# A change to a kernel

A Trainium2 kernel in raw Bass. Each change is traced through the code before it is run; then its result is given, and at the end why.

## The inputs

From the reference program:

~~~python
kernel_name = 'mk_xattn_ffn_d2_seqx_r8_39a107'
~~~

The reference program's inputs, by name, type and shape:

~~~text
x: float32 [64, 64, 256]
ctx_1024: float32 [64, 64, 128]
fside_BxSx2_0: float32 [64, 64, 2]
L0_xattn_Wq: float32 [256, 256]
L0_xattn_Wkv: float32 [128, 512]
L0_xattn_Wout: float32 [256, 256]
L0_xattn_bout: float32 [256]
L0_ffn_w_r: float32 [256]
L0_ffn_b_r: float32 []
L0_ffn_w1: float32 [256, 1024]
L0_ffn_b1: float32 [1024]
L0_ffn_w2: float32 [1024, 256]
L0_ffn_b2: float32 [256]
L1_xattn_Wq: float32 [256, 256]
L1_xattn_bq: float32 [256]
L1_xattn_Wk: float32 [128, 256]
L1_xattn_bk: float32 [256]
L1_xattn_Wv: float32 [128, 256]
L1_xattn_bv: float32 [256]
L1_xattn_Wkv_dca: float32 [128, 512]
L1_xattn_bkv_dca: float32 [512]
L1_xattn_qn_w: float32 [16]
L1_xattn_qn_b: float32 [16]
L1_xattn_kn_w: float32 [16]
L1_xattn_kn_b: float32 [16]
L1_xattn_kn_dca_w: float32 [16]
L1_xattn_kn_dca_b: float32 [16]
L1_xattn_Wo: float32 [256, 256]
L1_xattn_bo: float32 [256]
L1_ffn_gate_w: float32 [64, 256]
L1_ffn_wg: float32 [64, 256, 96]
L1_ffn_wu: float32 [64, 256, 96]
L1_ffn_wd: float32 [64, 96, 256]
~~~

## The kernel

This version passes the check below. Parts that the changes do not touch are left out, as marked.

~~~python
from contextlib import ExitStack
import numpy as np
import concourse.bass as bass
import concourse.mybir as mybir
F32 = mybir.dt.float32
U32 = mybir.dt.uint32
ALU = mybir.AluOpType
ACT = mybir.ActivationFunctionType
AX = mybir.AxisListType
P = 128
B, S, D = 64, 64, 256
C = 128
T = B * S
NT = T // P
KC = D // P
# ... lines 16 to 26 left out
FC = F // P
KEEP = S // 2
NQ = NT // 2
H1, HD1 = 16, 16
DCA = 16
MAIN = S - DCA
HR1 = H1 // KC // 2
NHP1 = H1 // 2
VW1 = 2 * 2 * HD1 + 4
HEAD_EPS = 1e-6
E, TOPK, I, CAP = 64, 8, 96, 64
# ... lines 38 to 43 stand in the diff
        step(n, n // 2, n % 2, [0 <= n - k < tiles for k in range(depth)])
    for n in range(first):
        peeled(n)
    with eng.Fori(first // 2, tiles // 2) as i:
        for u in range(2):
            step(2 * i + u, i, u, [True] * depth)
    for n in range(tiles, tiles + depth - 1):
        peeled(n)
def later(t, n):
    return not isinstance(t, int) or t >= n
def tile_of(buf, t):
    return buf[:, t, :] if isinstance(t, int) else buf[:, bass.ds(t, 1), :].rearrange("p a d -> p (a d)")
def column_of(buf, t):
    return buf[:, t:t + 1] if isinstance(t, int) else buf[:, bass.ds(t, 1)]
# ... lines 58 to 61 left out
def row_statistics(dve, k, done):
    mean_e, mean_o = k.raw[:, :, 1], k.raw[:, :, 4]
    dve.tensor_tensor(k.mean2[:, :], mean_e, mean_o, ALU.add).then_inc(done, 1)
    dve.tensor_tensor(k.apart[:, :], mean_e, mean_o, ALU.subtract).then_inc(done, 1)
    dve.tensor_tensor(k.square[:, :], k.raw[:, :, 2], k.raw[:, :, 5], ALU.add).then_inc(done, 1)
    dve.wait_ge(done, 2)
    dve.scalar_tensor_tensor(out=k.spread2[:, :], in0=k.apart[:, :], scalar=0.25, in1=k.apart[:, :],
                             op0=ALU.mult, op1=ALU.mult).then_inc(done, 1)
    dve.wait_ge(done, 4)
    dve.scalar_tensor_tensor(out=k.var[:, :], in0=k.square[:, :], scalar=1.0 / D, in1=k.spread2[:, :],
                             op0=ALU.mult, op1=ALU.add).then_inc(done, 1)
# ... lines 73 to 77 left out
def row_shifts(dve, k, scale_done, shift_done):
    dve.wait_ge(scale_done, 1)
    dve.scalar_tensor_tensor(out=k.nmr[:, :], in0=k.mean2[:, :], scalar=-0.5, in1=k.rstd[:, :],
                             op0=ALU.mult, op1=ALU.mult).then_inc(shift_done, 1)
# ... lines 82 to 84 left out
class Scope:
    def __init__(self, nc, stack):
        self.nc, self.stack = nc, stack
        self.signals = []
    def sb(self, name, shape, dt=F32):
        return self.stack.enter_context(self.nc.sbuf_tensor(name, shape, dt))
# ... lines 91 to 96 left out
def first_attention(nc, ins, k, bank):
    with ExitStack() as stack:
# ... lines 99 to 134 left out
        b_turn, b_q, b_k, b_v, b_s, b_pr, b_o = bank(0), bank(1), bank(2), bank(3), [bank(4), bank(5)], bank(6), bank(7)
# ... lines 136 to 147 left out
        block = inner.enter_context(nc.Block())
        @block.sync
        def _(sp):
            for dst, src in consts:
                sp.dma_start(dst, src).then_inc(a_const, 16)
            def load(t, i, u):
                if later(t, 2):
                    sp.wait_ge(ctx_in[u], 16 * i)
                    sp.wait_ge(a_v, t - 1)
                    sp.wait_ge(a_k, t - 1)
                sp.dma_start(ctx_t[:, u, :], ins["ctx_t"][:, bass.ds(t * P, P)]).then_inc(ctx_in[u], 16)
            for c, part_in in enumerate(x_in):
                part = slice(c * NT // len(x_in), (c + 1) * NT // len(x_in))
                sp.dma_start(k.xres[:, part, :], x_rows[:, part, :]).then_inc(part_in, 16)
            load(0, 0, 0)
            load(1, 0, 1)
            for dst, src in weights:
                sp.dma_start(dst, src).then_inc(a_weights, 16)
            with sp.Fori(1, NT // 2) as i:
                for u in range(2):
                    load(2 * i + u, i, u)
        @block.gpsimd
        def _(pool):
            for dst, src in k.later_loads:
                pool.dma_start(dst, src).then_inc(k.loaded, 16)
# ... lines 173 to 180 left out
            def step(n, i, u, on):
                if on[0]:
                    t = n
                    pool.wait_ge(a_xn, t + 1)
                    pool.tensor_tensor(tile_of(k.xres, t), tile_of(k.xres, t), bo[:, :], ALU.add).then_inc(a_bias, 1)
                    pool.wait_ge(a_krot, t + 1)
                    if later(t, 2):
                        pool.wait_ge(a_s, G0 * (t - 1))
                    for g in range(G0):
                        pool.tensor_tensor(k_bd[:, u, g, :, :], spread(k_rot[:, u, g, :], HG0),
                                           stretch(head_mask[:, :], S), ALU.mult).then_inc(a_kbd, 1)
            pipelined(pool, step, NT, 4)
        @block.tensor
        def _(pe):
# ... lines 195 to 299 left out
        def _(act):
# ... lines 301 to 345 left out
        def _(dve):
# ... lines 347 to 372 left out
            def step(n, i, u, on):
# ... lines 374 to 416 left out
                if on[0]:
# ... lines 418 to 421 left out
                    for b in range(2):
                        rows = slice(64 * b, 64 * b + 64)
# ... lines 424 to 440 left out
def kept_feed_forward(nc, ins, k, bank):
    with ExitStack() as stack:
# ... lines 443 to 451 left out
        hid = z.sb("f_hid", [P, 2, FC, P])
# ... lines 453 to 460 left out
        b_row, b_xs, b_pick, b_h, b_y, b_back = bank(0), bank(1), bank(2), [bank(3), bank(4)], bank(5), bank(6)
        inner = stack.enter_context(ExitStack())
        block = inner.enter_context(nc.Block())
        @block.gpsimd
        def _(pool):
            pool.memset(pick[:, :, :, :], 0.0).then_inc(f_fill, 1)
            pool.wait_ge(k.loaded, 16 * len(k.later_loads))
            heads = k.wcen[:, :].rearrange("p (h d) -> p h d", d=HD1)
            src, width, done = heads, HD1 // 2, 0
            while width:
                dst = k.wcen_sum[:, 0:6 * H1 * width].rearrange("p (h d) -> p h d", d=width)
                if done:
                    pool.wait_ge(f_centre, done)
                pool.tensor_tensor(dst, src[:, :, 0:width], src[:, :, width:2 * width], ALU.add).then_inc(f_centre, 1)
                src, width, done = dst, width // 2, done + 1
            pool.wait_ge(f_centre, done)
            means = k.wcen_sum[:, 0:6 * H1]
            pool.tensor_scalar(means, means, -1.0 / HD1, None, ALU.mult).then_inc(f_centre, 1)
            pool.wait_ge(f_centre, done + 1)
            pool.tensor_tensor(heads, heads, stretch(means, HD1), ALU.add).then_inc(f_centre, 1)
            pool.wait_ge(f_centre, done + 2)
        @block.tensor
        def _(pe):
            pe.wait_ge(k.loaded, 16 * len(k.later_loads))
            def step(n, i, u, on):
# ... lines 486 to 501 left out
                if on[1]:
                    pe.wait_ge(f_xsTc, m + 1)
                    for c in range(FC):
                        if c % 4 == 0 and later(m, 1):
                            pe.wait_ge(f_gelu, FC * (m - 1) + c + 4)
                        for d in range(KC):
                            mm = pe.matmul(b_h[c // 4][:, (c % 4) * P:(c % 4 + 1) * P], k.w1[:, d, c * P:(c + 1) * P],
                                           xs_t[:, v, d, :], start=(d == 0), stop=(d == KC - 1))
                        mm.then_inc(f_h, 1)
                if on[0]:
# ... lines 512 to 514 left out
                    for j in range(2):
                        pe.wait_ge(f_pick_done, 2 * q + j + 1)
                        for c in range(KC):
                            mm = pe.matmul(b_xs[:, c * P + j * 64:c * P + j * 64 + 64], xn[:, u, j, c * P:(c + 1) * P],
                                           pick[:, u, j, j * 64:j * 64 + 64], start=True, stop=True)
                    mm.then_inc(f_xsT, 1)
                    for j in range(2):
                        mm = pe.transpose(b_pick[:, j * P:(j + 1) * P], pick[:, u, j, :], k.ident[:, :])
                    mm.then_inc(f_pickT, 1)
                if on[1]:
                    if later(m, 1):
                        pe.wait_ge(f_ys_done, m)
                    for c in range(FC):
                        pe.wait_ge(f_gelu, FC * m + c + 1)
                        mm = pe.matmul(b_y[:, 0:D], hid[:, v, c, :], k.w2[:, c, :], start=(c == 0), stop=(c == FC - 1))
# ... lines 530 to 532 left out
        def _(act):
# ... lines 534 to 559 left out
        def _(dve):
# ... lines 561 to 564 left out
            def step(n, i, u, on):
# ... lines 566 to 587 left out
                if on[0]:
                    for j in range(2):
                        t = 2 * q + j
                        row, own = b_row[:, j * P:(j + 1) * P], score[:, u, j:j + 1]
# ... lines 592 to 623 left out
def second_attention(nc, ins, k, bank):
    with ExitStack() as stack:
# ... lines 626 to 643 left out
        halves = z.sb("g_halves", [P, 2, NHP1, 4, HD1])
# ... lines 645 to 659 left out
        b_turn, b_qk, b_v, b_pr = bank(0), bank(1), bank(2), bank(3)
# ... lines 661 to 664 left out
        block = inner.enter_context(nc.Block())
        @block.sync
        def _(sp):
            sp.wait_ge(g_fill, 2)
            def load(dst, done, used, t, i, u):
                if later(t, 2):
                    sp.wait_ge(done[u], 32 * i)
                    sp.wait_ge(used, t - 1)
                rows = ins["ctx_t"][:, bass.ds(t * P, P)].rearrange("c (b s) -> c b s", b=2)
                for kind, cols, _ in kinds:
                    sp.dma_start(dst[:, u, kind, :].rearrange("c (b s) -> c b s", b=2)[:, :, cols],
                                 rows[:, :, cols]).then_inc(done[u], 16)
            def both(t, i, u):
                load(keys_in, keys_done, g_qkp, t, i, u)
                load(vals_in, vals_done, g_v, t, i, u)
            both(0, 0, 0)
            both(1, 0, 1)
            with sp.Fori(1, NT // 2) as i:
                for u in range(2):
                    both(2 * i + u, i, u)
        @block.gpsimd
        def _(pool):
# ... lines 687 to 694 left out
            for h in range(2):
                rows = slice(64 * h, 64 * h + 64)
# ... lines 697 to 727 left out
        def _(pe):
# ... lines 729 to 738 left out
            def scores(a, u):
                for c in range(KC):
                    for r in range(2):
                        rows = slice(64 * r, 64 * r + 64)
# ... lines 743 to 834 left out
        def _(act):
# ... lines 836 to 839 left out
            def step(n, i, u, on):
# ... lines 841 to 885 left out
                if on[2]:
# ... lines 887 to 889 left out
                    for h in range(2):
                        rows = slice(64 * h, 64 * h + 64)
# ... lines 892 to 895 left out
        def _(dve):
# ... lines 897 to 901 left out
            def step(n, i, u, on):
                t, tk, a, w, f = n, n - 1, n - 2, n - 3, n - 4
                v = 1 - u
                if on[0]:
                    if later(t, 2):
                        dve.wait_ge(g_xnT, t - 1)
                    dve.tensor_scalar(xn[:, u, :], tile_of(k.xres, t), column_of(k.rstd, t), column_of(k.nmr, t),
                                      ALU.mult, ALU.add).then_inc(g_xn_s, 1)
                if on[1]:
                    dve.wait_ge(g_sq_s, tk + 1)
                    dve.tensor_reduce(var[:, v, :], sq[:, v, :].rearrange("p (h d) -> p h d", d=HD1), AX.X, ALU.add).then_inc(g_var_s, 1)
# ... lines 913 to 918 left out
                if on[1]:
# ... lines 920 to 922 left out
                    dve.tensor_tensor(hat[:, v, :].rearrange("p (h d) -> p h d", d=HD1), qk[:, v, :].rearrange("p (h d) -> p h d", d=HD1),
                                      stretch(hrstd[:, v, :], HD1), ALU.mult).then_inc(g_hat_s, 1)
                if on[2]:
                    if later(a, 2):
                        dve.wait_ge(g_prT, 2 * a - 2)
                    for kind, cols, count in kinds:
                        dve.wait_ge(g_top_s, 2 * a + kind + 1)
                        dve.tensor_tensor(su[:, :, cols], sc[:, :, cols], stretch(top[:, kind, :], count), ALU.subtract).then_inc(g_sub_s, 1)
                if on[4]:
                    dve.wait_ge(g_out, f + 1)
                    dve.wait_ge(g_bias, f + 1)
                    dve.tensor_tensor(tile_of(k.xres, f), b_turn[:, D:2 * D], tile_of(k.xres, f), ALU.add).then_inc(g_x3, 1)
# ... lines 935 to 941 left out
                if on[3]:
# ... lines 943 to 945 left out
                    dve.tensor_tensor(halves[:, v, :, :, :],
                                      o3[:, :, 0:4 * HD1].rearrange("p n (w d) -> p n w d", d=HD1),
                                      rcp[:, :, :].rearrange("p n (w a) -> p n w a", a=1).to_broadcast([P, NHP1, 4, HD1]),
                                      ALU.mult).then_inc(g_div, 1)
                if on[0]:
# ... lines 951 to 953 left out
                    dve.tensor_tensor(qk[:, u, :], b_qk[:, :], k.wcen[:, 4 * D:6 * D], ALU.add).then_inc(g_qk_s, 1)
# ... lines 955 to 958 left out
def route(nc, ins, k, bank, out, table):
    with ExitStack() as stack:
# ... lines 961 to 978 left out
        b_turn, b_log, b_vals = bank(0), [bank(1), bank(2)], bank(3)
# ... lines 980 to 984 left out
        block = inner.enter_context(nc.Block())
        @block.sync
        def _(sp):
            sp.dma_start(out[0:T, :].rearrange("(t p) d -> p t d", p=P), k.xres[:, :, :]).then_inc(r_x3, 16)
            sp.wait_ge(r_fill, 1)
            sp.dma_start(out[T:T + P, :], zero[:, 0:D]).then_inc(r_pad, 16)
            sp.dma_start(table[T:T + P, :], zero[:, :]).then_inc(r_pad, 16)
            def step(n, i, u, on):
                if on[1]:
                    m, v, t = n - 1, 1 - u, tile_at(i, u, 1)
                    sp.wait_ge(r_w, m + 1)
                    sp.dma_start(table[bass.ds(t * P, P), :], row[:, v, :]).then_inc(row_out[v], 16)
            pipelined(sp, step, NT, 2)
            for v in range(2):
                sp.wait_ge(row_out[v], 16 * (NT // 2))
            sp.wait_ge(r_pad, 32)
            sp.wait_ge(r_x3, 16)
        @block.gpsimd
        def _(pool):
            pool.memset(zero[:, :], 0.0).then_inc(r_fill, 1)
        @block.tensor
        def _(pe):
            def step(n, i, u, on):
                if on[2] and u == 1:
                    pe.wait_ge(r_vals_s, n - 1)
                    if later(n - 2, 2):
                        pe.wait_ge(r_found, i - 1)
                    pe.transpose(b_vals[:, 0:P], vals[:, :], k.ident[:, :]).then_inc(r_valsT, 1)
                if on[0]:
                    pe.wait_ge(r_xn, n + 1)
                    if later(n, 1):
                        pe.wait_ge(r_xnTc, n)
                    for c in range(KC):
                        m = pe.transpose(b_turn[:, c * P:(c + 1) * P], row[:, u, c * P:(c + 1) * P], k.ident[:, :])
                    m.then_inc(r_xnT, 1)
                    pe.wait_ge(r_xnTc, n + 1)
                    if later(n, 2):
                        pe.wait_ge(r_marked_s, n - 1)
                        pe.wait_ge(r_ex_s, n - 1)
                    for c in range(KC):
                        m = pe.matmul(b_log[u][:, 0:E], xn_t[:, u, c, :], k.gate[:, c, :], start=(c == 0), stop=(c == KC - 1))
                    m.then_inc(r_log, 1)
            pipelined(pe, step, NT, 3)
        @block.scalar
        def _(act):
            row_scales(act, k, r_stats, r_rowln, r_rowrstd)
            def step(n, i, u, on):
                if on[1]:
                    m, v = n - 1, 1 - u
                    act.wait_ge(r_neg_s, m + 1)
                    act.wait_ge(r_marked_s, m + 1)
                    if later(m, 2):
                        act.wait_ge(r_chosen_s, m - 1)
                    act.activation(ex[:, v, :], b_log[v][:, 0:E], ACT.Exp, bias=neg[:, v:v + 1]).then_inc(r_ex_s, 1)
                if on[2] and u == 1:
                    act.wait_ge(r_valsT, i)
                    act.activation(k.found[:, bass.ds((i - 1) * P, P)], b_vals[:, 0:P], ACT.Copy).then_inc(r_found, 1)
                if on[0]:
                    act.wait_ge(r_xnT, n + 1)
                    if later(n, 2):
                        act.wait_ge(r_log, n - 1)
                    act.activation(xn_t[:, u, :, :].rearrange("p c q -> p (c q)"), b_turn[:, 0:D], ACT.Copy).then_inc(r_xnTc, 1)
            pipelined(act, step, NT, 3)
        @block.vector
        def _(dve):
            row_statistics(dve, k, r_stats)
            row_shifts(dve, k, r_rowrstd, r_rownmr)
            def step(n, i, u, on):
                if on[1]:
                    dve.wait_ge(r_log, n)
                if on[0]:
# ... lines 1056 to 1059 left out
                    dve.tensor_scalar(row[:, u, 0:D], tile_of(k.xres, t), column_of(k.rstd, t), column_of(k.nmr, t),
                                      ALU.mult, ALU.add).then_inc(r_xn, 1)
                if on[1]:
                    m, v, t = n - 1, 1 - u, tile_at(i, u, 1)
                    dve.max(best[:, v, :], b_log[v][:, 0:E]).then_inc(r_best_s, 1)
# ... lines 1065 to 1067 left out
                    dve.tensor_scalar(neg[:, v:v + 1], best[:, v, 0:1], -1.0, None, ALU.mult).then_inc(r_neg_s, 1)
                    dve.match_replace(marked[:, v, :], best[:, v, :], b_log[v][:, 0:E], TAKEN).then_inc(r_marked_s, 1)
# ... lines 1070 to 1072 left out
                    dve.tensor_scalar(vals[:, E * v:E * v + E], marked[:, v, :], TAKEN, column_of(k.countdown, t),
                                      ALU.is_equal, ALU.mult).then_inc(r_vals_s, 1)
                    dve.wait_ge(r_ex_s, m + 1)
                    dve.scalar_tensor_tensor(out=chosen[:, v, :], in0=marked[:, v, :], scalar=TAKEN, in1=ex[:, v, :],
                                             op0=ALU.is_equal, op1=ALU.mult, accum_out=total[:, v:v + 1]).then_inc(r_chosen_s, 1)
                    dve.wait_ge(r_chosen_s, m + 1)
                    dve.reciprocal(share[:, v:v + 1], total[:, v:v + 1]).then_inc(r_share_s, 1)
                    dve.wait_ge(r_share_s, m + 1)
                    dve.tensor_scalar(row[:, v, D:ROW], chosen[:, v, :], share[:, v:v + 1], None, ALU.mult).then_inc(r_w, 1)
# ... lines 1082 to 1087 stand in the diff
        best = z.sb("s_best", [P, CAP])
        best_t = z.sb("s_best_t", [CAP, P])
        both = z.sb("s_both", [E, P])
        first = z.sb("s_first", [E, 2, CAP])
        value = z.sb("s_value", [P, NP_E])
        empty, name = z.sb("s_empty", [P, NP_E]), z.sb("s_name", [P, NP_E])
        (s_max, s_rep, s_turn, s_turnc, s_back, s_backc, s_max2, s_rep2, s_dup, s_last, s_value_s, s_empty_s,
         s_name_s, s_token, s_move
# ... lines 1096 to 1098 left out
        rounds = CAP // 8
        inner = stack.enter_context(ExitStack())
        block = inner.enter_context(nc.Block())
        def first_of(dve, found, best, max_done, rep_done):
            for r in range(rounds):
                if r:
                    dve.wait_ge(rep_done, r)
                dve.max(best[:, 8 * r:8 * r + 8], found).then_inc(max_done, 1)
# ... lines 1107 to 1112 stand in the diff
            dve.wait_ge(s_backc, 1)
            first_of(dve, both[:, :], first[:, 0, :], s_max2, s_rep2)
            dve.wait_ge(s_max2, rounds)
            dve.tensor_copy(first[:, 1, :], first[:, 0, :]).then_inc(s_dup, 1)
            dve.wait_ge(s_last, 1)
            for h in range(2):
                rows = slice(64 * h, 64 * h + 64)
                dve.tensor_copy(value[rows, :], bank(2)[rows, 0:E].rearrange("p (j e) -> p j e", e=2)[:, :, h]).then_inc(s_value_s, 1)
            dve.wait_ge(s_value_s, 2)
            dve.tensor_scalar(empty[:, :], value[:, :], 0.0, k.row_number[:, 0:1], ALU.is_equal, ALU.mult).then_inc(s_empty_s, 1)
            dve.tensor_scalar(name[:, :], value[:, :], -1.0, float(T), ALU.mult, ALU.add).then_inc(s_name_s, 1)
            dve.wait_ge(s_empty_s, 1)
            dve.wait_ge(s_name_s, 1)
            dve.tensor_tensor(k.token[:, :], empty[:, :], name[:, :], ALU.add).then_inc(s_token, 1)
            dve.wait_ge(s_token, 1)
            dve.tensor_scalar(k.move[:, :], k.token[:, :], -1.0, k.spare_row[:, 0:1], ALU.mult, ALU.add).then_inc(s_move, 1)
            dve.wait_ge(s_move, 1)
        @block.tensor
        def _(pe):
            pe.wait_ge(s_max, rounds)
            pe.transpose(bank(0)[0:CAP, 0:P], best[:, :], k.ident[:, :]).then_inc(s_turn, 1)
            pe.wait_ge(s_turnc, 1)
            for h in range(2):
                m = pe.transpose(bank(1)[0:E, h * CAP:(h + 1) * CAP], best_t[:, h * E:(h + 1) * E], k.ident[0:CAP, 0:CAP])
            m.then_inc(s_back, 1)
            pe.wait_ge(s_dup, 1)
            pe.transpose(bank(2)[:, 0:E], first[:, :, :].rearrange("e a c -> e (a c)"), k.ident[0:E, 0:E]).then_inc(s_last, 1)
        @block.scalar
        def _(act):
            act.wait_ge(s_turn, 1)
            act.activation(best_t[:, :], bank(0)[0:CAP, 0:P], ACT.Copy).then_inc(s_turnc, 1)
            act.wait_ge(s_back, 1)
            act.activation(both[:, :], bank(1)[0:E, 0:P], ACT.Copy).then_inc(s_backc, 1)
        inner.close()
        z.end()
# ... lines 1148 to 1327 stand in the diff
    return vector.rearrange("(a d) -> a d", a=1).to_broadcast([rows, vector.shape[0]])
def program(nc, ins, out, table):
    with ExitStack() as stack:
        z = Scope(nc, stack)
        psum = stack.enter_context(nc.psum_tensor("bank", [P, 8 * BANK], F32))
        def bank(first, count=1):
            return psum[:, first * BANK:(first + count) * BANK]
        k = Shared()
# ... lines 1336 to 1340 left out
        k.ident = z.sb("ident", [P, P])
        k.ln_eps = z.sb("ln_eps", [P, 1])
        k.loaded = stack.enter_context(nc.semaphore("loaded"))
# ... lines 1344 to 1346 left out
        k.same, k.earlier, k.slot = z.sb("same", [P, P]), z.sb("earlier", [P, P]), z.sb("slot", [P, 2 * KEEP])
# ... lines 1348 to 1367 left out
            (k.norms[:, :], ins["head_norms"]), (k.kind[:, :], ins["key_kind"]), (k.head_mask1[:, :], ins["head_mask1"])]
        k.gate = z.sb("gate", [P, KC, E])
        k.countdown = z.sb("countdown", [P, NT])
        k.row_number, k.spare_row, k.second = z.sb("row_number", [P, 1]), z.sb("spare_row", [P, 1]), z.sb("second", [P, 1])
        k.token, k.move = z.sb("token", [P, NP_E]), z.sb("move", [P, NP_E])
        k.later_loads += [
            (k.gate[:, :, :], ins["gate_t"].rearrange("(c p) e -> p c e", p=P)), (k.countdown[:, :], ins["countdown"]),
            (k.row_number[:, :], ins["row_number"]), (k.spare_row[:, :], ins["spare_row"]), (k.second[:, :], ins["second"])]
# ... lines 1376 to 1381 stand in the diff
            fill_slots(nc, ins, k, bank)
        experts(nc, ins, k, bank, out, table)
def shape_constants():
    p = np.arange(P)
    d = p % HD0
    freq = (ROPE_BASE ** (-np.arange(2, dtype=np.float32) / 2)).astype(np.float32)
    freq4 = np.zeros((4, P), np.float32)
    freq4[2 * (p // 64) + d // 4, p] = freq[(d % 4) // 2]
    same = (p[:, None] // S == p // S).astype(np.float32)
    kept = np.arange(2 * KEEP)
    return {
        "ident": np.eye(P, dtype=np.float32),
# ... lines 1394 to 1410 left out
def lay_out(a):
    laid = {n: v for n, v in a.items() if n not in ("ctx_1024", "fside_BxSx2_0", "L0_ffn_b_r", "L0_ffn_b1")}
# ... lines 1413 to 1415 left out
    laid["wk_swapped"] = swap_pairs(a["L0_xattn_Wkv"][:, 0:D])
    laid["ffn_b1_columns"] = np.ascontiguousarray(a["L0_ffn_b1"].reshape(FC, P).T)
    laid["ffn_b_r"] = a["L0_ffn_b_r"].reshape(1)
    for part, left, right in (("w", "L1_xattn_Wk", "L1_xattn_Wv"), ("b", "L1_xattn_bk", "L1_xattn_bv")):
        both = np.concatenate([np.asarray(laid.pop(left)), np.asarray(laid.pop(right))], axis=-1)
        heads = both.reshape(both.shape[:-1] + (H1, 2, HD1))
        for n, name in enumerate(("main_k_", "main_v_")):
            laid[name + part] = np.ascontiguousarray(heads[..., n, :]).reshape(both.shape[:-1] + (D,))
    laid["main_v_w"] = by_parity(laid["main_v_w"])
    laid["dca_v_w"] = by_parity(laid["L1_xattn_Wkv_dca"][:, D:2 * D])
    laid["value_bias_columns"] = np.ascontiguousarray(
        np.concatenate([laid.pop("main_v_b").reshape(KC, P), laid["L1_xattn_bkv_dca"][D:2 * D].reshape(KC, P)]).T)
# ... lines 1428 to 1433 stand in the diff
    from concourse import bacc
    from concourse.bass_utils import run_bass_kernel_spmd
    nc = bacc.Bacc("TRN2", target_bir_lowering=False, num_devices=1)
    laid = lay_out({n: np.asarray(v) for n, v in inputs.items()})
    arrays = {f"in_{n}": np.ascontiguousarray(v) for n, v in laid.items()}
    ins = {n: nc.dram_tensor(f"in_{n}", v.shape, mybir.dt.from_np(v.dtype), kind="ExternalInput").ap()
           for n, v in laid.items()}
    out = nc.dram_tensor("out", [T + P, D], F32, kind="ExternalOutput").ap()
    table = nc.dram_tensor("table", [T + P, ROW], F32, kind="Internal").ap()
    program(nc, ins, out, table)
    r = run_bass_kernel_spmd(nc, [arrays], core_ids=[0])
    return r.results[0]["out"][0:T].reshape(B, S, D)
~~~

## The check

Each version is built for the chip and then run in the instruction-level simulator with its race detector on. The run must end, and the outputs must be finite and agree with the reference within bounds. A version can fail by a data race, a semaphore race, a deadlock, NaN or inf, wrong values, a read of memory that it has not written, or a refusal by the build. The simulator fills memory that was never written with NaN and refuses most reads of bytes that still belong to an earlier tile.

## Change 1, to the kernel above

~~~diff
--- before.py
+++ after.py
@@ -38,6 +38,9 @@
 NP_E = E // 2
 ROW = D + E
 TAKEN = -3.0e38
+NB_E = NP_E // 2
+RING_E = 8
+GOT_E = 4
 def pipelined(eng, step, tiles, depth):
     first = depth + depth % 2
     def peeled(n):
@@ -1082,6 +1085,12 @@
             pipelined(dve, step, NT, 3)
         inner.close()
         z.end()
+def load_experts(sp, ins, k, n):
+    wide, down = 4 * KC * 2 * I, 4 * D
+    sp.dma_start(k.w_gu[:, n % RING_E, :, :, :].rearrange("p e c i -> p (e c i)"),
+                 ins["experts_in"][:, n * wide:(n + 1) * wide]).then_inc(k.w_in[n % RING_E], 16)
+    sp.dma_start(k.w_d[:, n % RING_E, :, :].rearrange("i e d -> i (e d)"),
+                 ins["experts_out"][:, n * down:(n + 1) * down]).then_inc(k.w_in[n % RING_E], 16)
 def fill_slots(nc, ins, k, bank):
     with ExitStack() as stack:
         z = Scope(nc, stack)
@@ -1107,6 +1116,10 @@
                 if r < rounds - 1:
                     dve.wait_ge(max_done, r + 1)
                     dve.match_replace(found, best[:, 8 * r:8 * r + 8], found, 0.0).then_inc(rep_done, 1)
+        @block.sync
+        def _(sp):
+            for n in range(RING_E):
+                load_experts(sp, ins, k, n)
         @block.vector
         def _(dve):
             first_of(dve, k.found[:, :], best, s_max, s_rep)
@@ -1148,180 +1161,170 @@
 def experts(nc, ins, k, bank, out, table):
     with ExitStack() as stack:
         z = Scope(nc, stack)
-        w_g, w_u = z.sb("e_w_g", [P, 2, 2, KC, I]), z.sb("e_w_u", [P, 2, 2, KC, I])
-        w_d = z.sb("e_w_d", [I, 2, 2, D])
-        tok = z.sb("e_tok", [P, 2])
-        idx = z.sb("e_idx", [P, 2], U32)
-        to = z.sb("e_to", [P, 2], U32)
-        got = z.sb("e_got", [P, 2, ROW])
-        got_t = z.sb("e_got_t", [P, 2, KC, P])
-        twin = z.sb("e_twin", [P, 2, P])
-        count, again = z.sb("e_count", [P, 2]), z.sb("e_again", [P, 2])
-        wcol = z.sb("e_wcol", [P, 2])
-        act_g = z.sb("e_act_g", [I, 2, P])
-        hid = z.sb("e_hid", [I, 2, P])
-        part = z.sb("e_part", [P, 2, D])
-        add = z.sb("e_add", [P, 2, D])
-        pace = z.sb("e_pace", [P, 3])
-        (e_w0, e_w1, e_tok_s, e_idx_s, e_got0, e_got1, e_row, e_twin_s, e_again_s, e_to_s, e_gotT, e_gotTc,
-         e_gu, e_silu, e_hid_s, e_y, e_wcol_s, e_part_s, e_sum, e_add_s, e_added, e_pace_fill, e_pace_get,
-         e_pace_add
+        idx = z.sb("e_idx", [P, NP_E], U32)
+        to = z.sb("e_to", [P, NB_E, 2], U32)
+        got = z.sb("e_got", [P, GOT_E, 2, ROW])
+        got_t = z.sb("e_got_t", [P, 2, 2, KC, P])
+        twin = z.sb("e_twin", [P, 2, 2, P])
+        count, again = z.sb("e_count", [P, 2, 2]), z.sb("e_again", [P, 2, 2])
+        shift = z.sb("e_shift", [P, 2, 2])
+        act_g = z.sb("e_act_g", [P, 2, 2, I])
+        hid = z.sb("e_hid", [P, 2, 2, I])
+        hid_t = z.sb("e_hid_t", [I, 2, 2, P])
+        part = z.sb("e_part", [P, 2, 2, D])
+        add = z.sb("e_add", [P, 2, 2, D])
+        (e_idx_s, e_got0, e_got1, e_got2, e_got3, e_gotT, e_gotTc, e_row, e_twin_s, e_again_s, e_shift_s, e_to_s,
+         e_gu, e_silu, e_hid_s, e_hidT, e_hidTc, e_y, e_part_s, e_sum, e_add_s, e_added
          ) = z.sems(
-             "e_w0 e_w1 e_tok_s e_idx_s e_got0 e_got1 e_row e_twin_s e_again_s e_to_s e_gotT e_gotTc e_gu e_silu "
-             "e_hid_s e_y e_wcol_s e_part_s e_sum e_add_s e_added e_pace_fill e_pace_get e_pace_add")
-        w_in, got_in = [e_w0, e_w1], [e_got0, e_got1]
-        b_row, b_turn, b_gu, b_y, b_sum = bank(0), bank(1), [bank(2), bank(3)], bank(4), bank(5)
+             "e_idx_s e_got0 e_got1 e_got2 e_got3 e_gotT e_gotTc e_row e_twin_s e_again_s e_shift_s e_to_s "
+             "e_gu e_silu e_hid_s e_hidT e_hidTc e_y e_part_s e_sum e_add_s e_added")
+        got_in = [e_got0, e_got1, e_got2, e_got3]
+        b_turn, b_row, b_gu, b_hid, b_y, b_sum = bank(0), bank(1), [bank(2), bank(3)], bank(4), bank(5), bank(6)
+        halves = [slice(0, CAP), slice(CAP, P)]
         inner = stack.enter_context(ExitStack())
         block = inner.enter_context(nc.Block())
         @block.sync
         def _(sp):
-            def load(j, i, u):
-                if later(j, 2):
-                    sp.wait_ge(w_in[u], 48 * i)
-                    sp.wait_ge(e_y, j - 1)
-                for dst, name in ((w_g, "L1_ffn_wg"), (w_u, "L1_ffn_wu")):
-                    sp.dma_start(dst[:, u, :, :, :].rearrange("p e c i -> p (e c) i"),
-                                 ins[name].rearrange("e (c p) i -> p (e c) i", p=P)[:, bass.ds(2 * KC * j, 2 * KC), :]
-                                 ).then_inc(w_in[u], 16)
-                sp.dma_start(w_d[:, u, :, :], ins["L1_ffn_wd"].rearrange("e i d -> i e d")[:, bass.ds(2 * j, 2), :]).then_inc(w_in[u], 16)
-            load(0, 0, 0)
-            load(1, 0, 1)
-            with sp.Fori(1, NP_E // 2) as i:
-                for u in range(2):
-                    load(2 * i + u, i, u)
+            for n in range(RING_E, NB_E):
+                sp.wait_ge(e_gu, n - RING_E + 1)
+                sp.wait_ge(e_y, n - RING_E + 1)
+                load_experts(sp, ins, k, n)
         @block.gpsimd
         def _(pool):
-            pool.memset(pace[:, :], 0.0).then_inc(e_pace_fill, 1)
-            pool.wait_ge(e_pace_fill, 1)
-            def step(n, i, u, on):
-                if on[0]:
-                    if later(n, 1):
-                        pool.wait_ge(e_pace_get, n)
-                    if later(n, 2):
-                        pool.wait_ge(e_gotT, n - 1)
-                        pool.wait_ge(e_wcol_s, 2 * (n - 1))
-                    pool.wait_ge(e_idx_s, n + 1)
-                    pool.tensor_tensor(pace[:, 0:1], pace[:, 2:3], pace[:, 2:3], ALU.add).then_inc(e_pace_get, 1)
-                    pool.indirect_dma_start(out=got[:, u, :], out_offset=None, in_=table[:, :],
-                                            in_offset=bass.IndirectOffsetOnAxis(ap=idx[:, u:u + 1], axis=0)).then_inc(got_in[u], 16)
-                if on[2]:
-                    j = n - 2
-                    if later(j, 1):
-                        pool.wait_ge(e_pace_add, j)
-                        pool.wait_ge(e_added, 16 * j)
-                    pool.wait_ge(e_add_s, j + 1)
-                    pool.tensor_tensor(pace[:, 1:2], pace[:, 2:3], pace[:, 2:3], ALU.add).then_inc(e_pace_add, 1)
-                    pool.indirect_dma_start(out=out[:, :], out_offset=bass.IndirectOffsetOnAxis(ap=to[:, u:u + 1], axis=0),
-                                            in_=add[:, u, :], in_offset=None, compute_op=ALU.add).then_inc(e_added, 16)
-            pipelined(pool, step, NP_E, 3)
-            pool.wait_ge(e_added, 16 * NP_E)
+            def gather(n, p):
+                if n >= GOT_E:
+                    pool.wait_ge(e_gotT, n - GOT_E + 1)
+                    pool.wait_ge(e_hid_s, 4 * (n - GOT_E + 1))
+                pool.indirect_dma_start(out=got[:, n % GOT_E, p, :], out_offset=None, in_=table[:, :],
+                                        in_offset=bass.IndirectOffsetOnAxis(ap=idx[:, 2 * n + p:2 * n + p + 1], axis=0)
+                                        ).then_inc(got_in[n % GOT_E], 16)
+            pool.wait_ge(e_idx_s, 1)
+            for n in range(GOT_E - 1):
+                for p in range(2):
+                    gather(n, p)
+            for n in range(NB_E):
+                pool.wait_ge(e_to_s, n + 1)
+                pool.wait_ge(e_add_s, n + 1)
+                for p in range(2):
+                    if n or p:
+                        pool.wait_ge(e_added, 16 * (2 * n + p))
+                    pool.indirect_dma_start(out=out[:, :], out_offset=bass.IndirectOffsetOnAxis(ap=to[:, n, p:p + 1], axis=0),
+                                            in_=add[:, n % 2, p, :], in_offset=None, compute_op=ALU.add).then_inc(e_added, 16)
+                    if n + GOT_E - 1 < NB_E:
+                        gather(n + GOT_E - 1, p)
+            pool.wait_ge(e_added, 32 * NB_E)
         @block.tensor
         def _(pe):
-            def step(n, i, u, on):
-                v = 1 - u
-                if on[2]:
-                    j = n - 2
-                    pe.wait_ge(e_part_s, j + 1)
-                    if later(j, 1):
-                        pe.wait_ge(e_add_s, j)
-                    pe.matmul(b_sum[:, 0:D], twin[:, u, :], part[:, u, :], start=True, stop=True).then_inc(e_sum, 1)
-                if on[0]:
-                    pe.wait_ge(e_tok_s, n + 1)
-                    if later(n, 1):
-                        pe.wait_ge(e_twin_s, n)
-                    pe.transpose(b_row[:, 0:P], tok[:, u:u + 1].to_broadcast([P, P]), k.ident[:, :]).then_inc(e_row, 1)
-                if on[1]:
-                    j = n - 1
-                    pe.wait_ge(got_in[v], 16 * (i + u))
-                    if later(j, 1):
-                        pe.wait_ge(e_gotTc, j)
-                    for c in range(KC):
-                        m = pe.transpose(b_turn[:, c * P:(c + 1) * P], got[:, v, c * P:(c + 1) * P], k.ident[:, :])
-                    m.then_inc(e_gotT, 1)
-                    pe.wait_ge(e_gotTc, j + 1)
-                    pe.wait_ge(w_in[v], 48 * (i + u))
-                    if later(j, 2):
-                        pe.wait_ge(e_hid_s, j - 1)
-                    for w, o in ((w_g, 0), (w_u, P)):
+            for n in range(NB_E + 1):
+                v, w, m = n % 2, (n - 1) % 2, n - 1
+                if n < NB_E:
+                    pe.wait_ge(got_in[n % GOT_E], 32 * (n // GOT_E + 1))
+                    if n:
+                        pe.wait_ge(e_gotTc, n)
+                    for p in range(2):
+                        for c in range(KC):
+                            mm = pe.transpose(b_turn[:, (p * KC + c) * P:(p * KC + c + 1) * P],
+                                              got[:, n % GOT_E, p, c * P:(c + 1) * P], k.ident[:, :])
+                    mm.then_inc(e_gotT, 1)
+                    if n:
+                        pe.wait_ge(e_twin_s, 2 * n)
+                    for p in range(2):
+                        mm = pe.transpose(b_row[:, p * P:(p + 1) * P], k.token[:, 2 * n + p:2 * n + p + 1].to_broadcast([P, P]),
+                                          k.ident[:, :])
+                    mm.then_inc(e_row, 1)
+                if n:
+                    pe.wait_ge(e_hidTc, n)
+                    if n >= 2:
+                        pe.wait_ge(e_part_s, n - 1)
+                    for p in range(2):
                         for e in range(2):
-                            for c in range(KC):
-                                m = pe.matmul(b_gu[v][0:I, o + e * CAP:o + (e + 1) * CAP], w[:, v, e, c, :],
-                                              got_t[:, v, c, e * CAP:(e + 1) * CAP], start=(c == 0), stop=(c == KC - 1))
-                    m.then_inc(e_gu, 1)
-                    pe.wait_ge(e_hid_s, j + 1)
-                    if later(j, 1):
-                        pe.wait_ge(e_part_s, j)
-                    for e in range(2):
-                        m = pe.matmul(b_y[e * CAP:(e + 1) * CAP, 0:D], hid[:, v, e * CAP:(e + 1) * CAP], w_d[:, v, e, :],
-                                      start=True, stop=True)
-                    m.then_inc(e_y, 1)
-            pipelined(pe, step, NP_E, 3)
+                            mm = pe.matmul(b_y[halves[e], p * D:(p + 1) * D], hid_t[:, w, p, halves[e]],
+                                           k.w_d[:, m % RING_E, 2 * p + e, :], start=True, stop=True)
+                    mm.then_inc(e_y, 1)
+                if n < NB_E:
+                    pe.wait_ge(e_gotTc, n + 1)
+                    pe.wait_ge(k.w_in[n % RING_E], 32 * (n // RING_E + 1))
+                    if n >= 2:
+                        pe.wait_ge(e_hid_s, 4 * (n - 1))
+                    for p in range(2):
+                        for c in range(KC):
+                            for e in range(2):
+                                mm = pe.matmul(b_gu[v][halves[e], p * 2 * I:(p + 1) * 2 * I], got_t[:, v, p, c, halves[e]],
+                                               k.w_gu[:, n % RING_E, 2 * p + e, c, :], start=(c == 0), stop=(c == KC - 1))
+                    mm.then_inc(e_gu, 1)
+                if n:
+                    pe.wait_ge(e_part_s, n)
+                    pe.wait_ge(e_twin_s, 2 * n)
+                    if n >= 2:
+                        pe.wait_ge(e_add_s, n - 1)
+                    for p in range(2):
+                        mm = pe.matmul(b_sum[:, p * D:(p + 1) * D], twin[:, w, p, :], part[:, w, p, :], start=True, stop=True)
+                    mm.then_inc(e_sum, 1)
+                if n < NB_E:
+                    pe.wait_ge(e_hid_s, 4 * (n + 1))
+                    if n:
+                        pe.wait_ge(e_hidTc, n)
+                    for p in range(2):
+                        mm = pe.transpose(b_hid[0:I, p * P:(p + 1) * P], hid[:, v, p, :], k.ident[:, :])
+                    mm.then_inc(e_hidT, 1)
         @block.scalar
         def _(act):
             act.preload_act_table(ACT.Silu)
-            def step(n, i, u, on):
-                v = 1 - u
-                if on[2]:
-                    j = n - 2
-                    act.wait_ge(e_sum, j + 1)
-                    if later(j, 2):
-                        act.wait_ge(e_added, 16 * (j - 1))
-                    act.activation(add[:, u, :], b_sum[:, 0:D], ACT.Copy).then_inc(e_add_s, 1)
-                if on[1]:
-                    j = n - 1
-                    act.wait_ge(e_gotT, j + 1)
-                    if later(j, 2):
-                        act.wait_ge(e_gu, j - 1)
-                    act.activation(got_t[:, v, :, :].rearrange("p c q -> p (c q)"), b_turn[:, 0:D], ACT.Copy).then_inc(e_gotTc, 1)
-                    act.wait_ge(e_gu, j + 1)
-                    if later(j, 2):
-                        act.wait_ge(e_hid_s, j - 1)
-                    act.activation(act_g[:, v, :], b_gu[v][0:I, 0:P], ACT.Silu).then_inc(e_silu, 1)
-            pipelined(act, step, NP_E, 3)
+            for n in range(NB_E + 1):
+                v, w, m = n % 2, (n - 1) % 2, n - 1
+                if n < NB_E:
+                    act.wait_ge(e_gotT, n + 1)
+                    if n >= 2:
+                        act.wait_ge(e_gu, n - 1)
+                    act.activation(got_t[:, v, :, :, :].rearrange("p j c q -> p (j c q)"), b_turn[:, :], ACT.Copy).then_inc(e_gotTc, 1)
+                    act.wait_ge(e_gu, n + 1)
+                    if n >= 2:
+                        act.wait_ge(e_hid_s, 4 * (n - 1))
+                    act.activation(act_g[:, v, :, :], b_gu[v][:, 0:4 * I].rearrange("p (j w i) -> p j w i", j=2, w=2)[:, :, 0, :],
+                                   ACT.Silu).then_inc(e_silu, 1)
+                if n:
+                    act.wait_ge(e_sum, n)
+                    if n >= 3:
+                        act.wait_ge(e_added, 32 * (n - 2))
+                    act.activation(add[:, w, :, :].rearrange("p j d -> p (j d)"), b_sum[:, :], ACT.Copy).then_inc(e_add_s, 1)
+                if n < NB_E:
+                    act.wait_ge(e_hidT, n + 1)
+                    if n >= 2:
+                        act.wait_ge(e_y, n - 1)
+                    act.activation(hid_t[:, v, :, :].rearrange("i j q -> i (j q)"), b_hid[0:I, 0:2 * P], ACT.Copy).then_inc(e_hidTc, 1)
         @block.vector
         def _(dve):
-            def step(n, i, u, on):
-                v = 1 - u
-                if on[0]:
-                    if later(n, 2):
-                        dve.wait_ge(e_to_s, n - 1)
-                        dve.wait_ge(got_in[u], 16 * i)
-                        dve.wait_ge(e_row, n - 1)
-                    dve.tensor_copy(tok[:, u:u + 1], column_of(k.token, n)).then_inc(e_tok_s, 1)
-                    dve.tensor_copy(idx[:, u:u + 1], column_of(k.token, n)).then_inc(e_idx_s, 1)
-                if on[1]:
-                    j = n - 1
-                    dve.wait_ge(got_in[v], 16 * (i + u))
-                    if later(j, 2):
-                        dve.wait_ge(e_part_s, j - 1)
-                    for h in range(2):
-                        rows = slice(64 * h, 64 * h + 64)
-                        dve.tensor_copy(wcol[rows, v:v + 1], got[rows, v, bass.ds(D + 2 * j + h, 1)]).then_inc(e_wcol_s, 1)
-                    dve.wait_ge(e_silu, j + 1)
-                    if later(j, 2):
-                        dve.wait_ge(e_y, j - 1)
-                    dve.tensor_tensor(hid[:, v, :], act_g[:, v, :], b_gu[v][0:I, P:2 * P], ALU.mult).then_inc(e_hid_s, 1)
-                if on[0]:
+            dve.tensor_copy(idx[:, :], k.token[:, :]).then_inc(e_idx_s, 1)
+            for n in range(NB_E + 1):
+                v, w, m = n % 2, (n - 1) % 2, n - 1
+                if n:
+                    dve.wait_ge(e_y, n)
+                    if n >= 3:
+                        dve.wait_ge(e_sum, n - 2)
+                    dve.tensor_copy(part[:, w, :, :].rearrange("p j d -> p (j d)"), b_y[:, :]).then_inc(e_part_s, 1)
+                if n < NB_E:
+                    dve.wait_ge(e_silu, n + 1)
+                    if n >= 2:
+                        dve.wait_ge(e_hidT, n - 1)
+                    for p in range(2):
+                        for h in range(2):
+                            e = D + 2 * (2 * n + p) + h
+                            dve.scalar_tensor_tensor(out=hid[halves[h], v, p, :], in0=act_g[halves[h], v, p, :],
+                                                     scalar=got[halves[h], n % GOT_E, p, e:e + 1],
+                                                     in1=b_gu[v][halves[h], (2 * p + 1) * I:(2 * p + 2) * I],
+                                                     op0=ALU.mult, op1=ALU.mult).then_inc(e_hid_s, 1)
                     dve.wait_ge(e_row, n + 1)
-                    dve.wait_ge(e_tok_s, n + 1)
-                    if later(n, 2):
+                    if n >= 2:
                         dve.wait_ge(e_sum, n - 1)
-                    dve.tensor_scalar(twin[:, u, :], b_row[:, 0:P], tok[:, u:u + 1], None, ALU.is_equal, ALU.add,
-                                      accum_out=count[:, u:u + 1]).then_inc(e_twin_s, 1)
-                    dve.wait_ge(e_twin_s, n + 1)
-                    dve.tensor_scalar(again[:, u:u + 1], count[:, u:u + 1], -1.0, k.second[:, 0:1], ALU.add, ALU.mult).then_inc(e_again_s, 1)
+                    for p in range(2):
+                        dve.tensor_scalar(twin[:, v, p, :], b_row[:, p * P:(p + 1) * P], k.token[:, 2 * n + p:2 * n + p + 1],
+                                          None, ALU.is_equal, ALU.add, accum_out=count[:, v, p:p + 1]).then_inc(e_twin_s, 1)
+                    dve.wait_ge(e_twin_s, 2 * (n + 1))
+                    dve.tensor_scalar(again[:, v, :], count[:, v, :], -1.0, k.second[:, 0:1], ALU.add, ALU.mult).then_inc(e_again_s, 1)
                     dve.wait_ge(e_again_s, n + 1)
-                    if later(n, 2):
-                        dve.wait_ge(e_added, 16 * (n - 1))
-                    dve.scalar_tensor_tensor(out=to[:, u:u + 1], in0=column_of(k.move, n), scalar=again[:, u:u + 1], in1=tok[:, u:u + 1],
-                                             op0=ALU.mult, op1=ALU.add).then_inc(e_to_s, 1)
-                if on[1]:
-                    dve.wait_ge(e_y, j + 1)
-                    dve.wait_ge(e_wcol_s, 2 * j + 2)
-                    if later(j, 2):
-                        dve.wait_ge(e_sum, j - 1)
-                    dve.tensor_scalar(part[:, v, :], b_y[:, 0:D], wcol[:, v:v + 1], None, ALU.mult).then_inc(e_part_s, 1)
-            pipelined(dve, step, NP_E, 3)
+                    dve.tensor_tensor(shift[:, v, :], again[:, v, :], k.move[:, 2 * n:2 * n + 2], ALU.mult).then_inc(e_shift_s, 1)
+                    dve.wait_ge(e_shift_s, n + 1)
+                    dve.tensor_tensor(to[:, n, :], shift[:, v, :], k.token[:, 2 * n:2 * n + 2], ALU.add).then_inc(e_to_s, 1)
         inner.close()
         z.end()
 def over_rows(vector, rows=P):
@@ -1376,6 +1379,8 @@
         first_attention(nc, ins, k, bank)
         kept_feed_forward(nc, ins, k, bank)
         second_attention(nc, ins, k, bank)
+        k.w_gu, k.w_d = z.sb("e_w_gu", [P, RING_E, 4, KC, 2 * I]), z.sb("e_w_d", [I, RING_E, 4, D])
+        k.w_in = [stack.enter_context(nc.semaphore(f"e_w{n}")) for n in range(RING_E)]
         with nc.sbuf_tensor("found", [P, T // 2], F32) as found:
             k.found = found
             route(nc, ins, k, bank, out, table)
@@ -1428,6 +1433,10 @@
     laid["gate_t"] = np.ascontiguousarray(laid.pop("L1_ffn_gate_w").T)
     laid["head_norms"] = np.ascontiguousarray(np.stack(
         [np.tile(a[f"L1_xattn_{n}"], P // HD1) for n in ("qn_w", "qn_b", "kn_w", "kn_b", "kn_dca_w", "kn_dca_b")], axis=1))
+    gate_up = np.stack([np.asarray(laid.pop("L1_ffn_wg")), np.asarray(laid.pop("L1_ffn_wu"))])
+    laid["experts_in"] = np.ascontiguousarray(
+        gate_up.reshape(2, E, KC, P, I).transpose(3, 1, 2, 0, 4).reshape(P, E * KC * 2 * I))
+    laid["experts_out"] = np.ascontiguousarray(np.asarray(laid.pop("L1_ffn_wd")).transpose(1, 0, 2).reshape(I, E * D))
     laid.update(shape_constants())
     return laid
 def kernel(**inputs):
~~~

### Trace

1. The hunks, in order.
- Constants: `NB_E` = 16, `RING_E` = 8, `GOT_E` = 4.
- `load_experts`: two DMAs into slot `n % 8` of `k.w_gu` and `k.w_d`, 32 on `k.w_in[n % 8]`.
- `fill_slots`: a sync queue loads batches 0 to 7.
- `experts`: unrolled, four experts per batch; banks `b_turn` 0, `b_row` 1, `b_gu` 2 and 3, `b_hid` 4, `b_y` 5, `b_sum` 6; `got` has four slots; the `pace` instructions are removed.
- `program`: allocates `k.w_gu`, `k.w_d` and eight semaphores.
- `lay_out`: `experts_in`, `experts_out`.

2. Layout. `gate_up` is (w, e, c, p, i), transposed to (p, e, c, w, i). A batch is `wide` = 4·2·192 = 1536 columns, matching `[4, KC, 2 * I]`, gate in 0:96, up in 96:192. `down` = 1024 matches `[4, D]`. Expert `2 * p + e` of batch n is 4n + 2p + e, and the weight column `D + 2 * (2 * n + p) + h` names the same expert; at n = 15, p = h = 1 it is 319 of 320.

3. Space. `k.w_gu` takes 49152 bytes per partition, `k.w_d` 32768, 80 KiB together. They are allocated after `second_attention`, so they sit beside `found` (8 KiB), `xres` and the route buffers. Experts' own buffers: `got` 10240, `got_t`, `part`, `add` 4096 each, the rest about 8 KiB. The other persistent allocations are left out, so the total cannot be formed.

4. Do the early loads survive the block end? The `fill_slots` sync queue never waits on `k.w_in`; the buffers and semaphores live on the `program` stack. The first reader has `pe.wait_ge(k.w_in[n % RING_E], 32 * (n // RING_E + 1))`: 32 at n = 0 and 7, 64 at n = 8 and 15. Both DMAs of a slot are needed for 32. Reload n = 8 waits `e_gu` ≥ 1 and `e_y` ≥ 1, the readers of slot 0, which themselves follow the wait for 32. The ring is closed. The body of `z.end()` is left out.

5. `got` ring. Gathers 0 to 2 follow `e_idx_s`. Gather 3 is issued at n = 0 into a fresh slot. Gather 4 (pool trip 1) waits `e_gotT` ≥ 1 and `e_hid_s` ≥ 4: the transposes and the four scalar reads of batch 0. PE waits 32 on `got_in[0]` at n = 0, 64 at n = 4, 128 on `got_in[3]` at n = 15. DVE reads `got` after `e_silu`, which follows `e_gu`, which follows PE's `got_in` wait, so the order holds through a chain. The last gather is batch 15 at trip 12.

6. Removed `pace`. These instructions chained Pool to itself and separated waits from DMAs. The waits that stay: `e_to_s`, `e_add_s` ≥ n+1 before the scatters, and `e_added` ≥ 16(2n+p): 16 at (0,1), 32 at (1,0), 496 at (15,1), 512 at the end. Each accumulating scatter follows the full completion of the previous one, as the Trainium skill's "DMA: Bandwidth & Descriptors" requires. ACT's wait 32(n−2) falls on a full count. With 32 gathers and 32 scatters of 128 rows unrolled, ring capacity could matter; outstanding work is at most six gathers and one scatter, and the Trainium skill does not say what the simulator allows.

7. Accumulation in `b_gu`. Order per p: (c0,e0) start, (c0,e1) start, (c1,e0), (c1,e1). Does the second start clear the first group? The Trainium skill's "PSUM — Partial Sum Buffer" says a start clears bits only over the bank on the quadrants written, and groups in different quadrants are independent. e = 0 writes partitions 0–63, e = 1 writes 64–127. p = 1's starts come after p = 0's groups have finished; only bits are cleared. These are column tiles over 128 rows, not row tiles. Columns reach 384 of 512.

8. Bank exclusion.
- Bank 0: PE waits `e_gotTc` ≥ n; ACT waits `e_gotT` ≥ n+1.
- Bank 1: PE waits `e_twin_s` ≥ 2n; DVE waits `e_row`.
- Banks 2/3: ACT reads after `e_gu`, DVE after `e_silu`, PE rewrites after `e_hid_s` ≥ 4(n−1), 4 at n = 2. ACT's next use of that bank is two trips on, behind the same count.
- Bank 4: `e_hidTc` ≥ n against `e_hidT` ≥ n+1. Only `[0:I, 0:256]` is written and read.
- Bank 5: batch m writes after `e_part_s` ≥ m; all 512 columns and both halves are written before the copy.
- Bank 6: `e_add_s` ≥ n−1 before, `e_sum` ≥ n after.

9. SBUF double buffers. `got_t` slot v: ACT waits `e_gu` ≥ n−1. `act_g`: `e_hid_s` ≥ 4(n−1). `hid`: `e_hidT` ≥ n−1. `hid_t`: `e_y` ≥ n−1 (batch n−2). `part` of batch m: `e_sum` ≥ m−1 from m = 2. `twin`: `e_sum` ≥ n−1. `add` of batch 2 (n = 3): `e_added` ≥ 32, batch 0's scatters. `to` is not reused.

10. DVE against itself. Reads after writes are waited: `e_twin_s`, `e_again_s`, `e_shift_s`. Is `count[:, v]` rewritten at n+2 over the read by `again` at n? `dve.wait_ge(e_again_s, n + 1)` at trip n closes it; `again` likewise by `e_shift_s`. `shift[:, v]` is read by the `to` instruction at n and rewritten at n+2; DVE never waits on `e_to_s`, and the old `dve.wait_ge(e_to_s, n - 1)` is gone. A chain is needed. The write at n+2 follows `dve.wait_ge(e_shift_s, n + 2)` of trip n+1, on an instruction issued after the `to` read; whether that counts as completion of the earlier one rests on the FIFO queue. Explicit chain: Pool waits `e_to_s` ≥ n+1, scatters n, ACT waits that at trip n+3, too late. Through gathers: gather n+3 follows the `e_to_s` wait, and DVE sees it at trip n+3, also too late. So the self-waits among the eight instructions between, each on a later instruction of the FIFO queue, cover it. The PSUM page calls the VectorE queue strict FIFO, and a later instruction's completion was awaited before the rewrite; the hazard is a write after a read.

11. Deadlock. Trip 0: PE turn, ACT copy, PE gate-up, silu, DVE hid and twin, PE `hidT`, ACT copy. Trip 1: PE `y` needs `e_hidTc` 1; DVE `part`; ACT `got_t` 1; PE gate-up 1, sum 0; ACT silu 1, add 0; Pool scatters 0, gathers 3. Trip 3: PE needs gather 3, whose second half follows `e_added` ≥ 16 only. Gather 4 needs add 1, made in ACT trip 2. Trip 16 runs `y`, part, sum, add for batch 15. No cycle forms.

12. Operands. `scalar_tensor_tensor` has one PSUM tensor input, and `act_g`, the `got` scalar and the output share `halves[h]`. The broadcast transpose now reads `k.token`, written in `fill_slots`. Scaling `hid` instead of `part` is linear and gives the same values; empty slots gather zero rows.

13. Weighing. No certain fault appears. The riskiest access is the rewrite of `shift[:, v, :]` after the `to` read, closed by `dve.wait_ge(e_shift_s, n + 1)` of the intervening trip on the in-order queue; a detector that does not credit this would report a data race. Space and Pool descriptor pacing are lesser unknowns. The forecast is a pass.

Verdict before the run: it passes the check (chance of passing: 62 in 100).

### Result

The version passed the check. It also gave the right result on a Trainium2 chip.

## Why change 1 passed

A near version failed with a data race:

~~~text
RaceCondition: Single-core race (core 0)
READ(out) without proper synchronization with prior op WRITE(out) that updates e_added to 48, but this READ only waited on e_added >= 32 since its last clear or decrement (160 increments before that are not counted). Both are SDMA packets (numbered per (queue, engine) ring, over the whole run, in the order their producers registered them): prior is packet #40 on SWDGE queue 0 (qPoolDynamic) engine 9; current is packet #41 on SWDGE queue 0 (qPoolDynamic) engine 9: same ring (engine 9), but no packet from #40 up to (not including) #41 carries DMB, and a bit on the later packet itself orders noth [cut]
[cut]
~~~

From that version to this one (the hunks that bear on the fault; 5 others are left out):

~~~diff
--- before.py
+++ after.py
@@ -1192,25 +1192,25 @@
         @block.gpsimd
         def _(pool):
-            def gather(n):
+            def gather(n, p):
                 if n >= GOT_E:
                     pool.wait_ge(e_gotT, n - GOT_E + 1)
                     pool.wait_ge(e_hid_s, 4 * (n - GOT_E + 1))
-                for p in range(2):
-                    pool.indirect_dma_start(out=got[:, n % GOT_E, p, :], out_offset=None, in_=table[:, :],
-                                            in_offset=bass.IndirectOffsetOnAxis(ap=idx[:, 2 * n + p:2 * n + p + 1], axis=0)
-                                            ).then_inc(got_in[n % GOT_E], 16)
+                pool.indirect_dma_start(out=got[:, n % GOT_E, p, :], out_offset=None, in_=table[:, :],
+                                        in_offset=bass.IndirectOffsetOnAxis(ap=idx[:, 2 * n + p:2 * n + p + 1], axis=0)
+                                        ).then_inc(got_in[n % GOT_E], 16)
             pool.wait_ge(e_idx_s, 1)
             for n in range(GOT_E - 1):
-                gather(n)
+                for p in range(2):
+                    gather(n, p)
             for n in range(NB_E):
                 pool.wait_ge(e_to_s, n + 1)
                 pool.wait_ge(e_add_s, n + 1)
-                if n:
-                    pool.wait_ge(e_added, 32 * n)
                 for p in range(2):
+                    if n or p:
+                        pool.wait_ge(e_added, 16 * (2 * n + p))
                     pool.indirect_dma_start(out=out[:, :], out_offset=bass.IndirectOffsetOnAxis(ap=to[:, n, p:p + 1], axis=0),
                                             in_=add[:, n % 2, p, :], in_offset=None, compute_op=ALU.add).then_inc(e_added, 16)
-                if n + GOT_E - 1 < NB_E:
-                    gather(n + GOT_E - 1)
+                    if n + GOT_E - 1 < NB_E:
+                        gather(n + GOT_E - 1, p)
             pool.wait_ge(e_added, 32 * NB_E)
         @block.tensor
~~~

The weakest place is the pair of accumulating scatters into `out` in each batch. `compute_op=ALU.add` reads the destination row and writes it back later, and a token chosen by several experts can be named by both `to[:, n, 0]` and `to[:, n, 1]`. The Trainium skill's "DMA: Bandwidth & Descriptors" gives the rule: two DMAs on one engine or queue are not ordered, and an accumulate beside another write of the same bytes can lose one; the later DMA must wait for the earlier one's completion semaphore.

The line that keeps it right stands inside the `p` loop: `pool.wait_ge(e_added, 16 * (2 * n + p))`. It asks for 16 at (0, 1), 32 at (1, 0), 48 at (1, 1) and 496 at (15, 1), so one scatter is in flight at a time. The kernel before the change had the same guard as `pool.wait_ge(e_added, 16 * j)`.

The near version waited once per batch, `pool.wait_ge(e_added, 32 * n)`. Its message has a READ(out) that waited for 32 against a WRITE(out) that raises `e_added` to 48, packets #40 and #41 on engine 9. These are likely the two scatters of batch 1; the message does not name the shared row. It refuses to count the same ring as order, in agreement with the skill page.

The trace in hindsight. Step 6 decided it, with the counts 16, 32, 496 and 512 on `e_added`; step 13 ranked the `shift` rewrite above this place. Step 10 is false in "eight instructions": between the `to` read at trip n and the `shift` write at trip n+2 stand 10 instructions of trip n+1 and 8 of trip n+2, 18 in all. Step 6 counts `e_to_s` among the waits that stay, but Pool's wait on it is new in this change. The result settles that the buffers fit, that the detector reports nothing on `shift`, and that the run ends without `pace`. Step 3 rested on left-out allocations, step 4 on the left-out body of `z.end()`.

To carry over. When a change puts several accumulating indirect scatters into one loop trip, check that each one whose rows can meet an earlier one's waits for the full completion count of that earlier scatter. A single wait per trip, placed ahead of the scatters, leaves the scatters inside the trip unordered, even on one queue.
